# Wider source-offset table, one pick comparison per node chunk, and short Vector instructions spaced between the long ones in the two-layer GNN kernel

A Trainium2 kernel in raw Bass, reviewed for correctness before it was run.

## The reference

~~~python
import numpy as np
import jax
import jax.numpy as jnp
def _softmax(x, axis=-1):
    return jax.nn.softmax(x, axis=axis)
def _gelu(x):
    return jax.nn.gelu(x, approximate=True)
def _silu(x):
    return jax.nn.silu(x)
def _sigmoid(x):
    return jax.nn.sigmoid(x)
def _layernorm(x, axis=-1, eps=1e-05):
    m = jnp.mean(x, axis=axis, keepdims=True)
    v = jnp.var(x, axis=axis, keepdims=True)
    return (x - m) / jnp.sqrt(v + eps)
def _scatter_add(tgt, idx, src, axis=0):
    return tgt.at[idx].add(src)
def _segment_sum(src, seg, n):
    return jax.ops.segment_sum(src, seg, n)
kernel_name = 'mk_gnn_preln_d2_gnn_r8_0fe3b5'
def setup_inputs(seed: int=0):
    np.random.seed(seed)
    _w = jnp.asarray
    def _rec_inputs():
        import jax
        import jax.numpy as jnp
        _gk = jax.random.key(seed)
        x = -0.0005121 + 1.001 * jax.random.normal(jax.random.fold_in(_gk, 1), (6250, 64), jnp.float32)
        src = jax.random.randint(jax.random.fold_in(_gk, 2), (200000,), 0, 6250, jnp.int32)
        dst = jnp.minimum((6250 * jax.random.uniform(jax.random.fold_in(_gk, 3), (200000,)) ** 2.0).astype(jnp.int32), 49999)
        _o = jnp.argsort(dst, stable=True)
        src = src[_o]
        dst = dst[_o]
        edge_attr_64 = -2.25437e-05 + 0.999858 * jax.random.normal(jax.random.fold_in(_gk, 12), (200000, 64), jnp.float32)
        edge_weight = jax.random.uniform(jax.random.fold_in(_gk, 13), (200000,), jnp.float32, 0.0, 1)
        return (x, src, dst, edge_attr_64, edge_weight)
    x, src, dst, edge_attr_64, edge_weight = _rec_inputs()
    def _L0_gnn_setup():
        import jax, jax.numpy as jnp
        import numpy as np
        N_NODES = 6250
        N_EDGES = 100000
        D_IN = 64
        D_OUT = 64
        key = jax.random.key(seed)
        k_x, k_src, k_dst, k_w, k_b = jax.random.split(key, 5)
        x = jax.random.normal(k_x, (N_NODES, D_IN), dtype=jnp.float32)
        edge_src = jax.random.randint(k_src, (N_EDGES,), 0, N_NODES, dtype=jnp.int64)
        edge_dst = jax.random.randint(k_dst, (N_EDGES,), 0, N_NODES, dtype=jnp.int64)
        edge_w = jnp.ones((N_EDGES,), dtype=jnp.float32)
        W = jax.random.normal(k_w, (D_IN, D_OUT), dtype=jnp.float32) * (1.0 / np.sqrt(D_IN))
        b = jax.random.normal(k_b, (D_OUT,), dtype=jnp.float32) * 0.01
        return {'x': x, 'edge_src': edge_src, 'edge_dst': edge_dst, 'edge_w': edge_w, 'W': W, 'b': b}
    _L0_gnn_all = _L0_gnn_setup()
    _L0_gnn_in = {k: v for k, v in _L0_gnn_all.items() if k in ('W', 'b')}
    del _L0_gnn_all
    def _L1_gnn_setup():
        import jax, jax.numpy as jnp
        import numpy as np
        N_NODES = 12500
        N_EDGES = 125000
        D_NODE = 64
        D_EDGE = 64
        key = jax.random.key(seed)
        ks = jax.random.split(key, 8)
        node_features = jax.random.normal(ks[0], (N_NODES, D_NODE), dtype=jnp.float32)
        edge_features = jax.random.normal(ks[1], (N_EDGES, D_EDGE), dtype=jnp.float32)
        src = jax.random.randint(ks[2], (N_EDGES,), 0, N_NODES)
        tgt = jax.random.randint(ks[3], (N_EDGES,), 0, N_NODES)
        fan_msg = D_NODE + D_EDGE
        W_msg = jax.random.uniform(ks[4], (fan_msg, D_NODE), dtype=jnp.float32, minval=-1.0 / np.sqrt(fan_msg), maxval=1.0 / np.sqrt(fan_msg))
        b_msg = jnp.zeros((D_NODE,), dtype=jnp.float32)
        W_upd = jax.random.uniform(ks[5], (D_NODE, D_NODE), dtype=jnp.float32, minval=-1.0 / np.sqrt(D_NODE), maxval=1.0 / np.sqrt(D_NODE))
        b_upd = jnp.zeros((D_NODE,), dtype=jnp.float32)
        eps = jnp.zeros((1,), dtype=jnp.float32)
        return {'node_features': node_features, 'edge_features': edge_features, 'W_msg': W_msg, 'b_msg': b_msg, 'W_upd': W_upd, 'b_upd': b_upd, 'eps': eps, 'src': src, 'tgt': tgt}
    _L1_gnn_all = _L1_gnn_setup()
    _L1_gnn_in = {k: v for k, v in _L1_gnn_all.items() if k in ('W_msg', 'b_msg', 'W_upd', 'b_upd', 'eps')}
    del _L1_gnn_all
    return {'x': x, 'src': src, 'dst': dst, 'edge_attr_64': edge_attr_64, 'edge_weight': edge_weight, 'L0_gnn_W': _L0_gnn_in['W'], 'L0_gnn_b': _L0_gnn_in['b'], 'L1_gnn_W_msg': _L1_gnn_in['W_msg'], 'L1_gnn_b_msg': _L1_gnn_in['b_msg'], 'L1_gnn_W_upd': _L1_gnn_in['W_upd'], 'L1_gnn_b_upd': _L1_gnn_in['b_upd'], 'L1_gnn_eps': _L1_gnn_in['eps']}
def reference(x, src, dst, edge_attr_64, edge_weight, L0_gnn_W, L0_gnn_b, L1_gnn_W_msg, L1_gnn_b_msg, L1_gnn_W_upd, L1_gnn_b_upd, L1_gnn_eps):
    import jax
    import jax.numpy as jnp
    def _L0_gnn_ref(x, edge_src, edge_dst, edge_w, W, b):
        import jax, jax.numpy as jnp
        import numpy as np
        N_NODES = 6250
        N_EDGES = 100000
        D_IN = 64
        D_OUT = 64
        h = x @ W + b
        msgs = edge_w[:, None] * h[edge_src]
        agg = jax.ops.segment_sum(msgs, edge_dst, num_segments=N_NODES)
        deg = jax.ops.segment_sum(edge_w, edge_dst, num_segments=N_NODES)
        agg = agg / (deg[:, None] + 1e-06)
        return jax.nn.relu(agg)
    def _L1_gnn_ref(node_features, edge_features, W_msg, b_msg, W_upd, b_upd, eps, src, tgt):
        import jax, jax.numpy as jnp
        import numpy as np
        N_NODES = 12500
        N_EDGES = 125000
        D_NODE = 64
        D_EDGE = 64
        src_feats = node_features[src]
        msg_in = jnp.concatenate([src_feats, edge_features], axis=-1)
        messages = jax.nn.gelu(msg_in @ W_msg + b_msg)
        agg = jax.ops.segment_sum(messages, tgt, num_segments=node_features.shape[0])
        h = (1.0 + eps) * node_features + agg
        out = jax.nn.gelu(h @ W_upd + b_upd)
        return out
    h = jnp.maximum(_layernorm(x, axis=-1), 0.0)
    x = x + _L0_gnn_ref(h, src, dst, edge_weight, L0_gnn_W, L0_gnn_b)
    h = jnp.maximum(_layernorm(x, axis=-1), 0.0)
    x = x + _L1_gnn_ref(h, edge_attr_64, L1_gnn_W_msg, L1_gnn_b_msg, L1_gnn_W_upd, L1_gnn_b_upd, L1_gnn_eps, src, dst)
    return x
_drawn_inputs = setup_inputs
def setup_inputs(seed=0):
    import zlib
    import numpy as np
    out = dict(_drawn_inputs(seed))
    spreads = {'L1_gnn_b_msg': (0.0, 0.1), 'L1_gnn_b_upd': (0.0, 0.382)}
    factors = {'edge_weight': 3.58, 'L0_gnn_b': 8.0}
    for name, (base, spread) in spreads.items():
        noise = np.random.default_rng([zlib.crc32(name.encode()), seed]).standard_normal(out[name].shape)
        drawn = base * np.exp(spread * noise) if base else spread * noise
        out[name] = jnp.asarray(drawn.astype(out[name].dtype))
    for name, factor in factors.items():
        out[name] = (out[name] * factor).astype(out[name].dtype)
    return out
~~~

## The kernel before

This version passed the check below.

Parts that the change does not touch are left out, as marked.

~~~python
import concourse.bass as bass
from concourse import mybir
from contextlib import ExitStack
def two_layer_gnn(
    nc: bass.Bass,
    x: bass.AP,
    src: bass.AP,
    dst: bass.AP,
    edge_attr: bass.AP,
    edge_weight: bass.AP,
    W0: bass.AP,
    b0: bass.AP,
    W_msg: bass.AP,
    b_msg: bass.AP,
    W_upd: bass.AP,
    b_upd: bass.AP,
    eps: bass.AP,
    out: bass.AP,
):
    fp32 = mybir.dt.float32
    i32 = mybir.dt.int32
    u16 = mybir.dt.uint16
    i16 = mybir.dt.int16
    bf16 = mybir.dt.bfloat16
    u32 = mybir.dt.uint32
    ALU = mybir.AluOpType
    ACT = mybir.ActivationFunctionType
    AX = mybir.AxisListType
    N, D = x.shape
    E = src.shape[0]
    P = 128
    PN = 125
    KN = 5
    CHUNK = PN * KN
    NC = N // CHUNK
    assert NC * CHUNK == N
    J = 8
    G = P * J
    SLOTS = 4
    NG = -(-E // G)
    NG = -(-NG // SLOTS) * SLOTS
    BODIES = NG // SLOTS
    LAST = NG - 1
    assert (NG - 1) * G < E <= NG * G
    TWICE = NG * G - E
    assert TWICE % J == 0
    WIN = 128
    MAXW = -(-N // WIN)
    DA = D + 1
    HALF = (P, NG - P)
    LN_EPS = 1e-5
    DEG_EPS = 1e-6
    NK = NC * KN
    JG = J - 1
    EXTRA = 2
    JP = [[JG - (layer == 0 and s == EXTRA) for s in range(SLOTS)] for layer in range(2)]
    SPLIT = 3
    PAIRS = NG // 2
    PE2 = 2 * P
    PE3 = 3 * P
    h0_table = nc.dram_tensor("h0_table", (N, D), fp32, kind="Internal").ap()
    p1_table = nc.dram_tensor("p1_table", (N, D), fp32, kind="Internal").ap()
    last_src = nc.dram_tensor("last_src", (2, NG, P), u16, kind="Internal").ap()
    x_view = x.rearrange("(c p k) d -> p c (k d)", p=PN, k=KN)
    out_view = out.rearrange("(c p k) d -> p c (k d)", p=PN, k=KN)
    h0_view = h0_table.rearrange("(c p k) d -> p c (k d)", p=PN, k=KN)
    p1_view = p1_table.rearrange("(c p k) d -> p c (k d)", p=PN, k=KN)
    UC = 2
    UNITS = NC // UC
    UN = UC * KN
    UQ = UN // 2
    UD = UN * D
    BANK = 512
    assert UC * UNITS == NC and UQ == 5
    CONSTS = 7
    ctx = ExitStack()
    with ctx:
        def sb(name, shape, dt=fp32):
            return ctx.enter_context(nc.sbuf_tensor(name, shape, dt))
        def sem(name):
            return ctx.enter_context(nc.semaphore(name))
        ident = sb("ident", [P, P])
        iota_i = sb("iota_i", [P, WIN], i32)
        iota = sb("iota", [P, WIN])
        ones_row = sb("ones_row", [1, P])
        W0_sb = sb("W0_sb", [DA, DA])
        W1a_sb = sb("W1a_sb", [P, P])
        bm_bc = sb("bm_bc", [PN, D])
        W1b_sb = sb("W1b_sb", [P, P])
        Wu_sb = sb("Wu_sb", [DA, D])
        eps_sb = sb("eps_sb", [P, 1])
        scale1 = sb("scale1", [P, 1])
        node_i = sb("node_i", [PN, 1], i32)
        node_f = sb("node_f", [PN, 1])
        parts = sb("parts", [PN, NK, SPLIT * D], bf16)
        src_bc = sb("src_bc", [PN, 2, PE3], u16)
        src_off = sb("src_off", [PN, PE3], i16)
        pick_all = sb("pick_all", [P, NK * (PE3 + PE2)], bf16)
        pick = [pick_all[:, 0:NK * PE3].rearrange("p (n e) -> p n e", n=NK),
                pick_all[:, NK * PE3:].rearrange("p (n e) -> p n e", n=NK)]
        flat_f = pick_all[:, :].bitcast(fp32)
        flat_i = pick_all[:, :].bitcast(i32)
        def prep(flat, n):
            return flat[:, n * 2 * G:(n + 1) * 2 * G].rearrange("p (h e) -> p h e", h=2)
        src_raw, dst_raw = prep(flat_i, 0), prep(flat_i, 1)
        src_f, dst_f, w_raw = prep(flat_f, 2), prep(flat_f, 3), prep(flat_f, 4)
        src_last = sb("src_last", [P, 2, 2, P], u16)
        src_tab = sb("src_tab", [P, NG * J], u16)
        dw_tab = sb("dw_tab", [P, NG, 2, J])
        stat = sb("stat", [P, 2, 4])
        stat_i = sb("stat_i", [P, 2, 1], i32)
        row_f = sb("row_f", [1, 3, NG])
        minus_row = sb("minus_row", [1, NG])
        row_i = sb("row_i", [1, NG, 4], i32)
        base_bc = sb("base_bc", [P, NG])
        x_sb = sb("x_sb", [PN, NC, KN * D])
        h_sb = sb("h_sb", [PN, NC, KN * D])
        sq = sb("sq", [PN, 2, UC, KN * D])
        ln_m = sb("ln_m", [PN, 4, NK])
        ln_eps = sb("ln_eps", [PN, 1])
        deg = sb("deg", [PN, 2, UC, KN])
        sums_sb = sb("sums_sb", [DA, N + WIN])
        idx = sb("idx", [P, SLOTS, J], i32)
        rows = sb("rows", [P, SLOTS, J, DA])
        ea = sb("ea", [P, SLOTS, J * D])
        eT = sb("eT", [P, J // 2 * P])
        room = sb("room", [P, 4 * J * D])
        pre = room[:, 0:2 * J * D].rearrange("p (i e) -> p i e", i=2)
        msg = room[:, 2 * J * D:].rearrange("p (i e) -> p i e", i=2)
        wrows = room[:, 0:2 * J * DA].rearrange("p (i j f) -> p i j f", i=2, j=J)
        hT = room[:, 0:2 * UQ * PN].rearrange("p (i e) -> p i e", i=2)
        dw = sb("dw", [P, SLOTS, 2, J])
        onehot = sb("onehot", [P, 2, J, WIN])
        tick = sb("tick", [1, SLOTS])
        ps = ctx.enter_context(nc.psum_tensor("ps", [P, 8, 512], fp32))
        psW = [ps[:, 0, 0:WIN], ps[:, 7, 0:WIN]]
        psT = ps[:, 1, :]
        psM = ps[:, 2, :]
        psR = [ps[:, 3:5, :], ps[:, 5:7, :]]
        psU = [ps[:, 1 + 2 * i:3 + 2 * i, :] for i in range(2)]
        psN = [ps[:, 1 + i, :] for i in range(2)]
        psH = ps[:, 5:7, :]
        psP = [ps[:, 0, :], ps[:, 7, :]]
        psS = ps[:, 7, :]
        psG = [ps[:, 3 + i, 0:SPLIT * D] for i in range(2)]
        psX = ps[:, 5, 0:SPLIT * D]
        s_w = sem("weights_loaded")
        s_x = [sem(f"x_loaded{u}") for u in range(UNITS)]
        s_src = sem("src_loaded")
        s_dst = sem("dst_loaded")
        s_wt = sem("edge_weight_loaded")
        s_const = sem("constants_ready")
        s_zero = sem("buffers_set")
        s_identf = sem("identity_step")
        s_dvm = sem("edge_table_step")
        s_srcf = sem("src_is_float")
        s_dstf = sem("dst_is_float")
        s_tr = sem("edge_array_transposed")
        s_srct = sem("src_table_part")
        s_dwt = sem("target_weight_table_part")
        s_stats = sem("group_stats_ready")
        s_stat_t = sem("group_stats_transposed")
        s_rowf = sem("base_row_ready")
        s_base_ps = sem("base_broadcast")
        s_tables = sem("edge_tables_ready")
        s_ln = sem("layer_norm_step")
        s_sub = [sem("centred0"), sem("centred1")]
        s_sq = [sem("squared0"), sem("squared1")]
        s_var = [sem("variance0_ready"), sem("variance1_ready")]
        s_std = [sem("std0_ready"), sem("std1_ready")]
        s_h = [sem("h0_ready"), sem("h1_ready")]
        s_tabw = [sem(f"table{n}_written") for n in range(2)]
        s_agg = sem("sums0_multiplied")
        s_x1 = sem("x1_ready")
        s_ht = sem("h1_transposed")
        s_htc = sem("h1_T_copied")
        s_seed = sem("sums_seeded")
        s_scale = sem("scale_ready")
        s_ones = sem("sums_row_of_ones")
        s_last = sem("last_sources_ready")
        s_lastw = sem("last_sources_written")
        s_bc = [[sem(f"src_broadcast{n}_{i}") for i in range(2)] for n in range(2)]
        s_off = [sem("src_offset0_ready"), sem("src_offset1_ready")]
        s_pick = [sem("pick0_ready"), sem("pick1_ready")]
        s_picked = [sem("picked0"), sem("picked1")]
        s_prow = [sem("picked_rows0_ready"), sem("picked_rows1_ready")]
        s_half = sem("pick0_half_ready")
        s_xused = sem("extra_half_picked")
        s_xpicked = sem("extra_picked")
        s_xrow = sem("extra_rows_ready")
        s_hi = [sem("high_part0"), sem("high_part1")]
# ... lines 192 to 225 left out
        def nodes_of(n):
            c, k = n // KN, n % KN
            return sums_sb[0:D, c * CHUNK:(c + 1) * CHUNK].rearrange("f (p k) -> f k p", k=KN)[:, k, :]
        @block.sync
        def _(sp):
# ... lines 231 to 245 left out
            def load_bc(layer, q, i):
                v = last_src[1].rearrange("g e -> (g e)")[bass.ds(q * PE2, PE2)].rearrange("(a n) -> a n", a=1)
                sp.dma_start(src_bc[:, i, 0:PE2], v.to_broadcast([PN, PE2])).then_inc(s_bc[layer][i], 16)
                if layer == 0 and i == 0:
                    v = last_src[0].rearrange("g e -> (g e)")[bass.ds((q + EXTRA // 2) * PE2, P)].rearrange(
                        "(a n) -> a n", a=1)
                    sp.dma_start(src_bc[:, i, PE2:PE3], v.to_broadcast([PN, P])).then_inc(s_bc[layer][i], 16)
            for u in range(UNITS):
                sp.wait_ge(s_h[0], u + 1)
# ... lines 255 to 262 left out
            sp.wait_ge(s_const, CONSTS)
            sp.dma_start(W0_sb[0:D, 0:D], W0).then_inc(s_w, 16)
            sp.dma_start(W0_sb[D:DA, 0:D], b0.rearrange("(a n) -> a n", a=1)).then_inc(s_w, 16)
            sp.dma_start(bm_bc[:, :], b_msg.rearrange("(a n) -> a n", a=1).to_broadcast([PN, D])).then_inc(s_w, 16)
            for h in range(2):
                sp.dma_start(W1a_sb[h * D:(h + 1) * D, h * D:(h + 1) * D], W_msg[0:D, :]).then_inc(s_w, 16)
                sp.dma_start(W1b_sb[h * D:(h + 1) * D, h * D:(h + 1) * D], W_msg[D:2 * D, :]).then_inc(s_w, 16)
            sp.dma_start(Wu_sb[0:D, :], W_upd).then_inc(s_w, 16)
            sp.dma_start(Wu_sb[D:DA, :], b_upd.rearrange("(a n) -> a n", a=1)).then_inc(s_w, 16)
            sp.dma_start(eps_sb[:, :], eps.rearrange("(a n) -> a n", a=1).to_broadcast([P, 1])).then_inc(s_w, 16)
            def load_ea(g, s):
                at = E - G if isinstance(g, int) and g == LAST else g * G
                v = edge_attr[bass.ds(at, G), :].rearrange("(p j) d -> p (j d)", j=J)
                sp.dma_start(ea[:, s, :], v).then_inc(s_ea[s], 16)
            for s in range(SLOTS):
                load_ea(s, s)
            def next_bc(layer, b, s):
                sp.wait_ge(s_pick[layer], 2 * b + (s // 2 + 2))
                load_bc(layer, 2 * b + (s // 2 + 3), (s // 2 + 1) % 2)
            sp.wait_ge(s_pick[0], 1)
            load_bc(0, 2, 0)
            with sp.Fori(0, BODIES - 2) as b:
                for s in (0, 2):
                    next_bc(0, b, s)
            next_bc(0, BODIES - 2, 0)
            sp.wait_ge(s_pick[0], PAIRS)
            for i in range(2):
                load_bc(1, i, i)
            sp.wait_ge(s_pick[1], 1)
            load_bc(1, 2, 0)
            for u in range(UNITS):
                sp.wait_ge(s_tabc, u + 1)
                sp.dma_start(unit(p1_view, u), unit(h_sb, u)).then_inc(s_tabw[1], 16)
            with sp.Fori(0, BODIES - 2) as b:
                for s in range(SLOTS):
                    sp.wait_ge(s_et, b * SLOTS + (s + 1))
                    load_ea((b + 1) * SLOTS + s, s)
                    if s % 2 == 0:
                        next_bc(1, b, s)
            for s in range(SLOTS):
                sp.wait_ge(s_et, (BODIES - 2) * SLOTS + s + 1)
                load_ea((BODIES - 1) * SLOTS + s, s)
                if s == 0:
                    next_bc(1, BODIES - 2, 0)
            for c in range(0, NC, 2):
                sp.wait_ge(s_fin, c + 2)
                sp.dma_start(out_view[:, c:c + 2, :], h_sb[:, c:c + 2, :]).then_inc(s_out, 16)
            sp.wait_ge(s_out, NC // 2 * 16)
        @block.gpsimd
        def _(pool):
            nc.gpsimd.memset(ident[:, :], 0.0).then_inc(s_identf, 1)
            pool.wait_ge(s_identf, 1)
            nc.gpsimd.affine_select(out=ident[:, :], in_=ident[:, :], compare_op=ALU.not_equal, fill=1.0,
                                    base=0, pattern=[[-1, P]], channel_multiplier=1).then_inc(s_const, 1)
            nc.gpsimd.iota(iota_i[:, :], pattern=[[1, WIN]], base=0, channel_multiplier=0).then_inc(s_const, 1)
            nc.gpsimd.memset(rows[:, :, :, D:DA], 1.0).then_inc(s_const, 1)
            nc.gpsimd.iota(node_i[:, :], pattern=[[1, 1]], base=0,
                           channel_multiplier=KN).then_inc(s_const, 1)
            nc.gpsimd.memset(sums_sb[:, :], 0.0).then_inc(s_zero, 1)
            pool.wait_ge(s_src, 48)
            nc.gpsimd.tensor_copy(src_f[:, 0, :], src_raw[:, 0, :])
            nc.gpsimd.tensor_copy(src_f[0:HALF[1], 1, :], src_raw[0:HALF[1], 1, :]).then_inc(s_srcf, 1)
            pool.wait_ge(s_dst, 48)
            nc.gpsimd.tensor_copy(dst_f[:, 0, :], dst_raw[:, 0, :])
            nc.gpsimd.tensor_copy(dst_f[0:HALF[1], 1, :], dst_raw[0:HALF[1], 1, :]).then_inc(s_dstf, 1)
            for layer, table in ((0, h0_table), (1, p1_table)):
                if layer == 1:
                    pool.wait_ge(s_agg, UNITS)
                    nc.gpsimd.memset(sums_sb[D:DA, :], 1.0).then_inc(s_ones, 1)
                pool.wait_ge(s_tabw[layer], UNITS * 16)
                with pool.Fori(layer * BODIES + 1, (layer + 1) * BODIES + 1) as turn:
                    for s in range(SLOTS):
                        pool.wait_ge(s_const, CONSTS)
                        pool.wait_ge(s_idx[s], turn)
                        pool.wait_ge(s_used[s], turn)
                        for j in range(JP[layer][s]):
                            nc.gpsimd.indirect_dma_start(
                                out=rows[:, s, j, 0:D], out_offset=None, in_=table[:, :],
                                in_offset=bass.IndirectOffsetOnAxis(ap=idx[:, s, j:j + 1].bitcast(u32), axis=0),
                            ).then_inc(s_gat[s], 16)
        @block.scalar
        def _(act):
            def copy_dw(layer, g, slot):
                nc.scalar.copy(dw[:, slot, :, :].rearrange("p q j -> p (q j)"),
                               dw_tab[:, bass.ds(g, 1), :, :].rearrange("p a q j -> p (a q j)")).then_inc(s_dw[layer], 1)
            def copy_idx(g, s):
                nc.scalar.copy(idx[:, s, :], src_tab[:, bass.ds(g * J, J)]).then_inc(s_idx[s], 1)
            def square(layer, u):
                act.wait_ge(s_sub[layer], u + 1)
                if u >= 2:
                    act.wait_ge(s_var[layer], u - 1)
                nc.scalar.activation(sq[:, u % 2, :, :], unit(h_sb, u), ACT.Square).then_inc(s_sq[layer], 1)
            def root(layer, u):
                at = slice(u * UN, (u + 1) * UN)
                act.wait_ge(s_var[layer], u + 1)
                nc.scalar.activation(ln_m[:, 2, at], ln_m[:, 1, at], ACT.Sqrt, bias=ln_eps[:, 0:1],
                                     scale=1.0 / D).then_inc(s_std[layer], 1)
            def high(layer, u):
                nc.scalar.copy(split_to(u)[:, :, 0:D], rows3(unit(h_sb, u))).then_inc(s_hi[layer], 1)
            def middle(layer, u):
                act.wait_ge(s_rest[layer], u + 1)
                nc.scalar.copy(split_to(u)[:, :, D:2 * D], rows3(sq[:, u % 2, :, :])).then_inc(s_mid[layer], 1)
            def take(first, to, done):
                for half in range(2):
                    r = HALF[half]
                    act.wait_ge(s_tr, first + half + 1)
                    for m in range(2):
                        last = nc.scalar.copy(
                            to[:, 4 * m:4 * m + 4, half * P:half * P + r],
                            psR[half][:, m, :].rearrange("p (j g) -> p j g", g=P)[:, :, 0:r])
                    last.then_inc(done, 1)
            for u in range(UNITS + 1):
                if u < UNITS:
# ... lines 376 to 459 left out
            for s in range(SLOTS):
                message(BODIES - 1, s)
                if s < 2:
                    copy_dw(1, NG - SLOTS + s + 2, s + 2)
            for c in range(NC):
                act.wait_ge(s_fin_mm, c + 1)
                nc.scalar.activation(h_sb[:, c, :], psN[c % 2][0:PN, 0:KN * D], ACT.Gelu_apprx_tanh).then_inc(s_fin_g, 1)
        @block.tensor
        def _(pe):
            pe.wait_ge(s_const, CONSTS)
            def turn(a, half, to):
                r = HALF[half]
                v = a[0:r, half, :].rearrange("r (p j) -> r j p", j=J)
                for j in range(J):
                    last = nc.tensor.transpose(to[:, j // 4, (j % 4) * P:(j % 4) * P + r],
# ... lines 475 to 479 left out
            pe.wait_ge(s_stats, 1)
            for half in range(2):
                r = HALF[half]
                for q in range(2):
                    last = nc.tensor.transpose(psS[0:1, q * 256 + half * P:q * 256 + half * P + r],
                                               stat[0:r, half, q * 3:q * 3 + 1], ident[0:r, 0:r])
            last.then_inc(s_stat_t, 1)
            pe.wait_ge(s_dstf, 1)
# ... lines 488 to 494 left out
            pe.wait_ge(s_wt, 48)
            for half in range(2):
                pe.wait_ge(s_dwt, half + 1)
                turn(w_raw, half, psR[half])
            def gather(layer, b, s, shift):
                g = b * SLOTS + (s + shift)
# ... lines 501 to 503 left out
                if shift:
                    pe.wait_ge(s_prow[layer], g)
                for n in range(NK):
                    last = nc.tensor.matmul(psG[(s + shift) % 2], pick[(s + shift) // 2 % 2][0:PN, n, at:at + P],
                                            parts[:, n, :], start=(n == 0), stop=(n == NK - 1))
                last.then_inc(s_picked[layer], 1)
            def extra(q):
                for n in range(q * NK // 4, (q + 1) * NK // 4):
                    last = nc.tensor.matmul(psX, pick[0][0:PN, n, PE2:PE3], parts[:, n, :],
                                            start=(n == 0), stop=(n == NK - 1))
                return last
            def next_extra(b, s, last_body):
# ... lines 516 to 560 left out
            def sums_product(sums, c, W, width, to):
                v = sums[:, c * CHUNK:(c + 1) * CHUNK].rearrange("f (p k) -> f k p", k=KN)
                for k in range(KN):
                    last = nc.tensor.matmul(to[0:PN, k * width:(k + 1) * width], v[:, k, :], W,
                                            start=True, stop=True)
# ... lines 566 to 628 left out
            pe.wait_ge(s_acc[1], NG + 2)
            for c in range(NC):
                if c >= 2:
                    pe.wait_ge(s_fin_g, c - 1)
                sums_product(sums_sb, c, Wu_sb[:, :], D, psN[c % 2]).then_inc(s_fin_mm, 1)
        @block.vector
        def _(dve):
# ... lines 636 to 654 left out
            def centre(layer, u):
                step(nc.vector.tensor_reduce(m(0, u), rows3(unit(x_sb, u)), AX.X, ALU.add))
                nc.vector.scalar_tensor_tensor(out=rows3(unit(h_sb, u)), in0=mb(0, u), scalar=-1.0 / D,
                                               in1=rows3(unit(x_sb, u)), op0=ALU.mult,
                                               op1=ALU.add).then_inc(s_sub[layer], 1)
            def variance(layer, u):
                dve.wait_ge(s_sq[layer], u + 1)
                nc.vector.tensor_reduce(m(1, u), rows3(sq[:, u % 2, :, :]), AX.X, ALU.add).then_inc(s_var[layer], 1)
            def normed(layer, u):
                dve.wait_ge(s_std[layer], u + 1)
                step(nc.vector.reciprocal(m(3, u), m(2, u)))
                nc.vector.scalar_tensor_tensor(out=rows3(unit(h_sb, u)), in0=rows3(unit(h_sb, u)), scalar=0.0,
                                               in1=mb(3, u), op0=ALU.max, op1=ALU.mult).then_inc(s_h[layer], 1)
            def rest(layer, u):
                dve.wait_ge(s_hi[layer], u + 1)
                if u >= 2:
                    dve.wait_ge(s_parts[layer], u - 1)
                nc.vector.tensor_tensor(rows3(sq[:, u % 2, :, :]), rows3(unit(h_sb, u)), split_to(u)[:, :, 0:D],
                                        ALU.subtract).then_inc(s_rest[layer], 1)
            def low(layer, u):
                dve.wait_ge(s_mid[layer], u + 1)
                nc.vector.tensor_tensor(split_to(u)[:, :, 2 * D:3 * D], rows3(sq[:, u % 2, :, :]),
                                        split_to(u)[:, :, D:2 * D], ALU.subtract).then_inc(s_parts[layer], 1)
            for u in range(UNITS + 2):
                if u < UNITS:
                    dve.wait_ge(s_x[u], 16)
                    centre(0, u)
                if u >= 2:
                    normed(0, u - 2)
                if 1 <= u <= UNITS:
                    variance(0, u - 1)
            dve.wait_ge(s_const, CONSTS)
            meta(nc.vector.tensor_copy(iota[:, :], iota_i[:, :]))
            meta(nc.vector.tensor_copy(node_f[:, :], node_i[:, :]))
            meta(nc.vector.memset(minus_row[:, :], -1.0))
            dve.wait_ge(s_dstf, 1)
            for half in range(2):
                r = HALF[half]
                nc.vector.tensor_reduce(stat[0:r, half, 0:1], dst_f[0:r, half, :], AX.X, ALU.min)
                meta(nc.vector.tensor_reduce(stat[0:r, half, 1:2], dst_f[0:r, half, :], AX.X, ALU.max))
                meta(nc.vector.tensor_tensor(stat[0:r, half, 2:3], stat[0:r, half, 1:2], stat[0:r, half, 0:1],
                                             ALU.subtract))
                meta(nc.vector.tensor_copy(stat_i[0:r, half, :], stat[0:r, half, 2:3]))
                meta(nc.vector.tensor_scalar(stat_i[0:r, half, :], stat_i[0:r, half, :], 7, None,
                                             ALU.logical_shift_right))
                last = nc.vector.tensor_scalar_add(stat[0:r, half, 3:4], stat_i[0:r, half, :], 1.0)
            last.then_inc(s_stats, 1)
            dve.wait_ge(s_stat_t, 1)
            meta(nc.vector.tensor_copy(row_f[:, 0:2, :],
                                       psS[0:1, :].rearrange("a (q g) -> a q g", q=2)[:, :, 0:NG]))
            nc.vector.tensor_tensor_scan(row_f[:, 2, :], row_f[:, 1, :], minus_row[:, :], 0.0,
                                         ALU.add, ALU.add).then_inc(s_rowf, 1)
            dve.wait_ge(s_rowf, 1)
            meta(nc.vector.scalar_tensor_tensor(out=row_f[:, 2, :], in0=row_f[:, 2, :], scalar=1.0,
                                                in1=row_f[:, 1, :], op0=ALU.add, op1=ALU.subtract))
            meta(nc.vector.tensor_copy(row_i[:, :, 0:3].rearrange("a g q -> a q g"), row_f[:, :, :]))
            rest(0, 0)
            rest(0, 1)
            dve.wait_ge(s_base_ps, 1)
            meta(nc.vector.tensor_copy(base_bc[:, :], psS[:, 0:NG]))
            dve.wait_ge(s_dwt, 2)
            meta(nc.vector.tensor_tensor(dw_tab[:, :, 0, :], dw_tab[:, :, 0, :],
                                         base_bc[:, :].unsqueeze(2).to_broadcast([P, NG, J]), ALU.subtract))
            nc.vector.memset(dw_tab[0:TWICE // J, LAST, 0, :], -1e6).then_inc(s_tables, 1)
            def onehots(slot, done):
                for j in range(J):
                    last = nc.vector.tensor_scalar(onehot[:, slot % 2, j, :], iota[:, :], dw[:, slot, 0, j:j + 1],
                                                   None, ALU.is_equal)
                last.then_inc(done, 1)
            def first_onehots(layer, b, s, shift):
                dve.wait_ge(s_dw[layer], b * SLOTS + (s + shift + 1))
                onehots((s + shift) % SLOTS, s_oh[layer])
            def width(layer, i):
                return PE3 if layer == 0 and i == 0 else PE2
            def offsets(layer, i, turn, q):
                w = width(layer, i)
                dve.wait_ge(s_bc[layer][i], turn * (32 if w == PE3 else 16))
                nc.vector.tensor_scalar(src_off[:, 0:w], src_bc[:, i, 0:w], node_f[:, 0:1], None,
                                        ALU.subtract).then_inc(s_off[layer], 1)
                dve.wait_ge(s_off[layer], q + 1)
            def pick_half(layer, i, half):
                w = width(layer, i)
                for n in range(half * NK // 2, (half + 1) * NK // 2):
                    last = nc.vector.tensor_scalar(pick[i][0:PN, n, 0:w], src_off[:, 0:w],
                                                   float(n // KN * CHUNK + n % KN), None, ALU.is_equal)
                if half == 1:
                    last.then_inc(s_pick[layer], 1)
                return last
            def next_pick(layer, b, s):
                if s % 2:
                    dve.wait_ge(s_picked[layer], b * SLOTS + (s + 1))
                    dve.wait_ge(s_pick[layer], 2 * b + (s + 3) // 2)
                    if layer == 0 and s == 1:
                        dve.wait_ge(s_xused, b + 1)
                    offsets(layer, (s + 3) // 2 % 2, b + ((s + 3) // 4 + 1), 2 * b + (s + 3) // 2)
                    last = pick_half(layer, (s + 3) // 2 % 2, 0)
                    if layer == 0 and s == 1:
                        last.then_inc(s_half, 1)
                else:
                    pick_half(layer, (s // 2 + 1) % 2, 1)
            def second_pick(layer):
                dve.wait_ge(s_pick[layer], 1)
                offsets(layer, 1, 1, 1)
                pick_half(layer, 1, 0)
            def picked_rows(layer, b, s, shift):
                slot = (s + shift) % SLOTS
                dve.wait_ge(s_picked[layer], b * SLOTS + (s + shift + 1))
                nc.vector.tensor_reduce(rows[:, slot, JG, 0:D], psG[slot % 2].rearrange("p (q d) -> p d q", q=SPLIT),
                                        AX.X, ALU.add).then_inc(s_prow[layer], 1)
            def extra_rows(b):
                dve.wait_ge(s_xpicked, b + 1)
                nc.vector.tensor_reduce(rows[:, EXTRA, JG - 1, 0:D], psX.rearrange("p (q d) -> p d q", q=SPLIT),
                                        AX.X, ALU.add).then_inc(s_xrow, 1)
            def windows_of(b, s):
                g = b * SLOTS + s
                base = dve.value_load(row_i[0:1, bass.ds(g, 1), 0], min_val=0, max_val=N - 1)
                count = dve.value_load(row_i[0:1, bass.ds(g, 1), 1], min_val=1, max_val=MAXW)
                return base, count
            def sums(layer, b, s, width, base, count):
                g = b * SLOTS + s
                par = s % 2
                dve.wait_ge(s_win[layer], b * SLOTS + (s + 1))
                dve.wait_ge(s_acc[layer], b * SLOTS + (s + 2))
                to = sums_sb[0:width, bass.ds(base, WIN)]
                nc.vector.tensor_tensor(to, to, psW[par][0:width, :], ALU.add).then_inc(s_acc[layer], 1)
                with dve.If(count > 1):
                    before = dve.value_load(row_i[0:1, bass.ds(g, 1), 2], min_val=0, max_val=MAXW * NG)
                    dve.wait_ge(s_acc[layer], b * SLOTS + (s + 3))
                    dve.sem_inc(s_passed, 1)
                    with dve.Fori(0, count - 1) as i:
                        k = before + i + 1
                        nc.vector.tensor_scalar_add(dw[:, s, 0, :], dw[:, s, 0, :],
                                                    -float(WIN)).then_inc(s_more_dw[layer], 1)
                        dve.wait_ge(s_more_dw[layer], k)
                        onehots(s, s_more_oh[layer])
                        dve.wait_ge(s_more_win[layer], k)
                        at_node = nc.s_assert_within(base + i * WIN + WIN, 0, N - 1, skip_runtime_bounds_check_because=(
                            "a group has just enough windows to reach its greatest target, which is below N"))
                        to = sums_sb[0:width, bass.ds(at_node, WIN)]
                        nc.vector.tensor_tensor(to, to, psW[par][0:width, :], ALU.add).then_inc(s_more_acc[layer], 1)
                        dve.wait_ge(s_more_acc[layer], k)
                nc.vector.memset(tick[:, s:s + 1], 0.0).then_inc(s_done, 1)
# ... lines 797 to 808 left out
            def first(b, last_body):
                for s in range(SLOTS):
                    if not (last_body and s == SLOTS - 1):
                        first_onehots(0, b, s, 1)
                    if not last_body or s == 0:
                        next_pick(0, b, s)
                    base, count = windows_of(b, s)
                    if not (last_body and s == SLOTS - 1):
                        picked_rows(0, b, s, 1)
# ... lines 818 to 826 left out
                    elif last_body and s == 3:
                        dve.wait_ge(s_picked[0], NG)
                        second_pick(1)
                    sums(0, b, s, DA, base, count)
            with dve.Fori(0, BODIES - 1) as b:
                first(b, False)
            first(BODIES - 1, True)
            def residual(u):
                dve.wait_ge(s_agg, u + 1)
                agg = psU[u % 2][0:PN, :, 0:KN * DA].rearrange("p c (k f) -> p c k f", f=DA)
                xu = unit(x_sb, u).rearrange("p c (k d) -> p c k d", d=D)
                hu = unit(h_sb, u).rearrange("p c (k d) -> p c k d", d=D)
                step(nc.vector.tensor_scalar_add(deg[:, 0, :, :], agg[:, :, :, D], DEG_EPS))
                step(nc.vector.reciprocal(deg[:, 1, :, :], deg[:, 0, :, :]))
                step(nc.vector.tensor_tensor(hu, agg[:, :, :, 0:D],
                                             deg[:, 1, :, :].unsqueeze(3).to_broadcast([PN, UC, KN, D]), ALU.mult))
                nc.vector.scalar_tensor_tensor(out=xu, in0=hu, scalar=0.0, in1=xu,
                                               op0=ALU.max, op1=ALU.add).then_inc(s_x1, 1)
                dve.wait_ge(s_x1, u + 1)
            def table_rows(u):
                dve.wait_ge(s_tab, u + 1)
                flat = unit(h_sb, u).rearrange("p c e -> p (c e)")
                for i, (lo, hi) in enumerate(((0, BANK), (BANK, UD))):
                    last = nc.vector.tensor_tensor(
                        flat[:, lo:hi].rearrange("p (t d) -> p t d", d=D),
                        psP[i][0:PN, 0:hi - lo].rearrange("p (t d) -> p t d", d=D),
                        bm_bc[:, :].unsqueeze(1).to_broadcast([PN, (hi - lo) // D, D]), ALU.add)
                last.then_inc(s_tabc, 1)
            dve.wait_ge(s_w, 16 * 10)
# ... lines 856 to 873 left out
            def message_sum(b, s, shift):
# ... lines 875 to 880 left out
                nc.vector.tensor_tensor(pre[:, slot % 2, :].rearrange("p (j d) -> p j d", d=D),
                                        psM.rearrange("p (j d) -> p j d", d=D), rows[:, slot, :, 0:D],
                                        ALU.add).then_inc(s_used[slot], 1)
            first_onehots(1, 0, 0, 0)
            picked_rows(1, 0, 0, 0)
            message_sum(0, 0, 0)
            def second(b, last_body):
                for s in range(SLOTS):
                    if not (last_body and s == SLOTS - 1):
                        first_onehots(1, b, s, 1)
                    if not last_body or s == 0:
                        next_pick(1, b, s)
                    base, count = windows_of(b, s)
                    if not (last_body and s == SLOTS - 1):
                        picked_rows(1, b, s, 1)
                        message_sum(b, s, 1)
                    sums(1, b, s, D, base, count)
            with dve.Fori(0, BODIES - 1) as b:
                second(b, False)
            second(BODIES - 1, True)
            for c in range(NC):
                dve.wait_ge(s_fin_g, c + 1)
                nc.vector.tensor_tensor(h_sb[:, c, :], h_sb[:, c, :], x_sb[:, c, :], ALU.add).then_inc(s_fin, 1)
_INS = ["x", "src", "dst", "edge_attr_64", "edge_weight", "L0_gnn_W", "L0_gnn_b", "L1_gnn_W_msg",
        "L1_gnn_b_msg", "L1_gnn_W_upd", "L1_gnn_b_upd", "L1_gnn_eps"]
_OUTS = [((6250, 64), "float32")]
def kernel(**inputs):
# ... lines 908 to 913 left out
    for name in _INS:
        a = _np.ascontiguousarray(inputs[name])
        arrays[f"in_{name}_dram"] = a
        args.append(nc.dram_tensor(f"in_{name}_dram", a.shape, _mybir.dt.from_np(a.dtype), kind="ExternalInput").ap())
    for i, (shape, dtype) in enumerate(_OUTS):
        dt = _mybir.dt.from_np(_np.dtype(dtype))
        args.append(nc.dram_tensor(f"out_{i}_dram", shape, dt, kind="ExternalOutput").ap())
# ... lines 921 to 925 left out
~~~

## The change

The pick matrices are built with fewer, longer Vector instructions. Offsets are kept for all five node residues (`src_off[:, k, :]`), so one `tensor_scalar` comparison fills five rows of `pick` for a whole chunk instead of one row. Long two-port Vector instructions keep GpSimd off the shared SBUF port, so a tiny `tensor_reduce` (`one_port`) is placed between groups of them. This lets descriptor generation for the indirect gathers proceed.

~~~diff
--- before.py
+++ after.py
@@ -89,13 +89,13 @@
         W1b_sb = sb("W1b_sb", [P, P])
         Wu_sb = sb("Wu_sb", [DA, D])
         eps_sb = sb("eps_sb", [P, 1])
         scale1 = sb("scale1", [P, 1])
-        node_i = sb("node_i", [PN, 1], i32)
-        node_f = sb("node_f", [PN, 1])
+        node_i = sb("node_i", [PN, KN], i32)
+        node_f = sb("node_f", [PN, KN])
         parts = sb("parts", [PN, NK, SPLIT * D], bf16)
         src_bc = sb("src_bc", [PN, 2, PE3], u16)
-        src_off = sb("src_off", [PN, PE3], i16)
+        src_off = sb("src_off", [PN, KN, PE3], i16)
         pick_all = sb("pick_all", [P, NK * (PE3 + PE2)], bf16)
         pick = [pick_all[:, 0:NK * PE3].rearrange("p (n e) -> p n e", n=NK),
                 pick_all[:, NK * PE3:].rearrange("p (n e) -> p n e", n=NK)]
         flat_f = pick_all[:, :].bitcast(fp32)
@@ -131,8 +131,9 @@
         hT = room[:, 0:2 * UQ * PN].rearrange("p (i e) -> p i e", i=2)
         dw = sb("dw", [P, SLOTS, 2, J])
         onehot = sb("onehot", [P, 2, J, WIN])
         tick = sb("tick", [1, SLOTS])
+        pause = sb("pause", [1, 1])
         ps = ctx.enter_context(nc.psum_tensor("ps", [P, 8, 512], fp32))
         psW = [ps[:, 0, 0:WIN], ps[:, 7, 0:WIN]]
         psT = ps[:, 1, :]
         psM = ps[:, 2, :]
@@ -315,9 +316,9 @@
             nc.gpsimd.affine_select(out=ident[:, :], in_=ident[:, :], compare_op=ALU.not_equal, fill=1.0,
                                     base=0, pattern=[[-1, P]], channel_multiplier=1).then_inc(s_const, 1)
             nc.gpsimd.iota(iota_i[:, :], pattern=[[1, WIN]], base=0, channel_multiplier=0).then_inc(s_const, 1)
             nc.gpsimd.memset(rows[:, :, :, D:DA], 1.0).then_inc(s_const, 1)
-            nc.gpsimd.iota(node_i[:, :], pattern=[[1, 1]], base=0,
+            nc.gpsimd.iota(node_i[:, :], pattern=[[1, KN]], base=0,
                            channel_multiplier=KN).then_inc(s_const, 1)
             nc.gpsimd.memset(sums_sb[:, :], 0.0).then_inc(s_zero, 1)
             pool.wait_ge(s_src, 48)
             nc.gpsimd.tensor_copy(src_f[:, 0, :], src_raw[:, 0, :])
@@ -715,29 +716,39 @@
             dve.wait_ge(s_dwt, 2)
             meta(nc.vector.tensor_tensor(dw_tab[:, :, 0, :], dw_tab[:, :, 0, :],
                                          base_bc[:, :].unsqueeze(2).to_broadcast([P, NG, J]), ALU.subtract))
             nc.vector.memset(dw_tab[0:TWICE // J, LAST, 0, :], -1e6).then_inc(s_tables, 1)
+            def one_port():
+                nc.vector.tensor_reduce(pause[:, :], minus_row[:, 0:2], AX.X, ALU.add)
             def onehots(slot, done):
                 for j in range(J):
+                    if j == J // 2:
+                        one_port()
                     last = nc.vector.tensor_scalar(onehot[:, slot % 2, j, :], iota[:, :], dw[:, slot, 0, j:j + 1],
                                                    None, ALU.is_equal)
                 last.then_inc(done, 1)
+                one_port()
             def first_onehots(layer, b, s, shift):
                 dve.wait_ge(s_dw[layer], b * SLOTS + (s + shift + 1))
                 onehots((s + shift) % SLOTS, s_oh[layer])
             def width(layer, i):
                 return PE3 if layer == 0 and i == 0 else PE2
             def offsets(layer, i, turn, q):
                 w = width(layer, i)
                 dve.wait_ge(s_bc[layer][i], turn * (32 if w == PE3 else 16))
-                nc.vector.tensor_scalar(src_off[:, 0:w], src_bc[:, i, 0:w], node_f[:, 0:1], None,
-                                        ALU.subtract).then_inc(s_off[layer], 1)
+                for k in range(KN):
+                    last = nc.vector.tensor_scalar(src_off[:, k, 0:w], src_bc[:, i, 0:w], node_f[:, k:k + 1], None,
+                                                   ALU.subtract)
+                last.then_inc(s_off[layer], 1)
+                one_port()
                 dve.wait_ge(s_off[layer], q + 1)
             def pick_half(layer, i, half):
                 w = width(layer, i)
-                for n in range(half * NK // 2, (half + 1) * NK // 2):
-                    last = nc.vector.tensor_scalar(pick[i][0:PN, n, 0:w], src_off[:, 0:w],
-                                                   float(n // KN * CHUNK + n % KN), None, ALU.is_equal)
+                for c in range(half * NC // 2, (half + 1) * NC // 2):
+                    if c % (NC // 2) in (2, 4):
+                        one_port()
+                    last = nc.vector.tensor_scalar(pick[i][0:PN, c * KN:(c + 1) * KN, 0:w], src_off[:, :, 0:w],
+                                                   float(c * CHUNK), None, ALU.is_equal)
                 if half == 1:
                     last.then_inc(s_pick[layer], 1)
                 return last
             def next_pick(layer, b, s):
~~~

## The check

The check is the build for the chip, then a run in the instruction-level simulator with its race detector on. The run must end, and the outputs must be finite and agree with the reference within bounds. The ways it can end:

A. it passes
B. a data race: two accesses to the same memory (SBUF, PSUM or DRAM) that nothing orders, a PSUM bank conflict among them
C. a semaphore race: a wait that different increments can meet, or an increment or clear that is not ordered with a wait and can change what the wait sees
D. deadlock or hang: instructions wait on each other for ever, whether the build finds the cycle, the simulator stops, or the run times out
E. NaN or inf turns up in an output or on the way
F. wrong values: finite, but they differ from the reference by more than the check allows
G. a read of memory that was never written or still holds another tile's data, or an access out of bounds
H. the build refuses the kernel: no space, an operand or instruction that the hardware rules do not allow, or a check of the builder such as low-precision accumulation
I. the chip stops the program with an error

## The review, before the run

**Index arithmetic.** `iota(node_i, pattern=[[1, KN]], channel_multiplier=KN)` gives 5p+k. Row n = 5c+k of `pick` is therefore true when src − (5p+k) = 625c. The old test was src − 5p = 625c+k, which is the same. Offsets lie in −624..6249, exact in i16 and in fp32. Safe.

**Coverage.** `range(half * NC // 2, (half + 1) * NC // 2)` gives c = 0..4 and 5..9, so n = 0..24 and 25..49 as before. Output `[125, 5, w]` and input `src_off[:, :, 0:w]` agree for w = 384 and w = 256. Safe.

**Space.** `src_off` grows from 768 to 3840 bytes per partition. Summing the visible tensors gives about 208,700 bytes plus small padding. The Trainium skill's SBUF page leaves about 208 KiB (212,992 bytes) usable. It fits with roughly 4 KB spare.

**`src_off` ordering.** Five writes precede one increment of `s_off`. The increment sits on the last write, and `dve.wait_ge(s_off[layer], q + 1)` stands before the comparisons. Reuse is still held by `dve.wait_ge(s_pick[layer], 2 * b + (s + 3) // 2)`, or by `s_pick >= 1` in `second_pick`. Safe.

**Semaphore counts.** `s_off` and `s_pick` still rise once per pair, `s_half` once per body except the last, and `s_oh` once per group. `last` is always a `tensor_scalar`, never the pause, so each signal still covers the real data. No wait value changes, so no new deadlock appears.

**`src_bc` reuse.** SP reloads it after `s_pick`, which comes after all five offset reads. Safe.

**`pick` against PE.** `s_picked` and `s_xused` still guard the rewrite. Safe.

**`one_port` operands.** `minus_row` is initialised under `meta` before the first call and no visible line rewrites it. The `[1,2]` to `[1,1]` reduction has the same form as the `stat` reductions. Its value is never consumed, so numerics cannot change.

**`pause` output.** This is the place that deserves the least trust. Every call writes the same four bytes, with no `then_inc` and no wait. In `onehots` the sequence is:
- four comparisons;
- a write of `pause`;
- four more comparisons, the last incrementing `done`;
- another write of `pause`.

No Vector wait lies between the two writes. The increment of `done` follows the first write, but Vector does not wait on it before the second. `pick_half` repeats the pattern at c%5 = 2 and 4, with two comparisons between and no wait. In `offsets` the pause precedes the wait on `s_off`, but the increment being awaited precedes that pause, so the wait does not cover it.

Program order alone must therefore order these write-after-write pairs. The rest of the kernel does not rely on that:
- `rest` waits on Vector's own `s_parts` before rewriting `sq`.
- `offsets` is preceded by Vector's own `s_pick`.
- The subtract on `dw_tab` is wrapped in `meta` before the overlapping `memset`.
- The other dummy target, `tick[:, s:s+1]`, has one column per slot, so a column returns only four groups later.

No visible older line has an unguarded same-engine overlap on Vector. The Trainium skill's VectorE page says the drain between Vector instructions does not make a same-engine read-after-write safe without a semaphore or an intervening Vector instruction. It does not settle write-after-write. On silicon, two in-order writes of an unread scalar are harmless. A detector that counts an instruction as finished only once a semaphore has been observed would report the second `pause` write. The first such pair falls in the first `onehots` or `pick_half` call.

If the detector accepts in-order writes from one engine, nothing else found here stops the kernel. A rotating column with a matching wait, or an increment and wait on each pause, would close the question.

Chances: A 42%, B 51%, C 1%, D 1%, E 0.5%, F 1.5%, G 1%, H 1.5%, I 0.5%.

Forecast: B.

## The result

The version failed with a data race.

~~~text
RaceCondition: Single-core race (core 0)
WRITE(pause) without proper synchronization with prior op WRITE(pause) which is DVE instruction #69, but this WRITE is only synchronized with DVE instructions through #68.
Prior Instruction I-3510 : DVE TensorReduce out=[dt.float32@pause_set:[[1, 1], [1, 1]]] in=[dt.float32@minus_row_set:[[196, 1], [1, 2]]] op=AluOpType.add axis=AxisListType.X 
Current Instruction I-3514 : DVE TensorReduce out=[dt.float32@pause_set:[[1, 1], [1, 1]]] in=[dt.float32@minus_row_set:[[196, 1], [1, 2]]] op=AluOpType.add axis=AxisListType.X 
~~~

## The repair

A later version passed the same check. Against the failing version:

~~~diff
--- before.py
+++ after.py
@@ -67,18 +67,19 @@
     p1_view = p1_table.rearrange("(c p k) d -> p c (k d)", p=PN, k=KN)
     UC = 2
     UNITS = NC // UC
     UN = UC * KN
     UQ = UN // 2
     UD = UN * D
     BANK = 512
     assert UC * UNITS == NC and UQ == 5
     CONSTS = 7
+    PAUSES = 160
     ctx = ExitStack()
     with ctx:
         def sb(name, shape, dt=fp32):
             return ctx.enter_context(nc.sbuf_tensor(name, shape, dt))
         def sem(name):
             return ctx.enter_context(nc.semaphore(name))
         ident = sb("ident", [P, P])
         iota_i = sb("iota_i", [P, WIN], i32)
         iota = sb("iota", [P, WIN])
@@ -126,19 +127,19 @@
         eT = sb("eT", [P, J // 2 * P])
         room = sb("room", [P, 4 * J * D])
         pre = room[:, 0:2 * J * D].rearrange("p (i e) -> p i e", i=2)
         msg = room[:, 2 * J * D:].rearrange("p (i e) -> p i e", i=2)
         wrows = room[:, 0:2 * J * DA].rearrange("p (i j f) -> p i j f", i=2, j=J)
         hT = room[:, 0:2 * UQ * PN].rearrange("p (i e) -> p i e", i=2)
         dw = sb("dw", [P, SLOTS, 2, J])
         onehot = sb("onehot", [P, 2, J, WIN])
         tick = sb("tick", [1, SLOTS])
-        pause = sb("pause", [1, 1])
+        pause = sb("pause", [1, PAUSES])
         ps = ctx.enter_context(nc.psum_tensor("ps", [P, 8, 512], fp32))
         psW = [ps[:, 0, 0:WIN], ps[:, 7, 0:WIN]]
         psT = ps[:, 1, :]
         psM = ps[:, 2, :]
         psR = [ps[:, 3:5, :], ps[:, 5:7, :]]
         psU = [ps[:, 1 + 2 * i:3 + 2 * i, :] for i in range(2)]
         psN = [ps[:, 1 + i, :] for i in range(2)]
         psH = ps[:, 5:7, :]
         psP = [ps[:, 0, :], ps[:, 7, :]]
@@ -711,20 +712,22 @@
             meta(nc.vector.tensor_copy(row_i[:, :, 0:3].rearrange("a g q -> a q g"), row_f[:, :, :]))
             rest(0, 0)
             rest(0, 1)
             dve.wait_ge(s_base_ps, 1)
             meta(nc.vector.tensor_copy(base_bc[:, :], psS[:, 0:NG]))
             dve.wait_ge(s_dwt, 2)
             meta(nc.vector.tensor_tensor(dw_tab[:, :, 0, :], dw_tab[:, :, 0, :],
                                          base_bc[:, :].unsqueeze(2).to_broadcast([P, NG, J]), ALU.subtract))
             nc.vector.memset(dw_tab[0:TWICE // J, LAST, 0, :], -1e6).then_inc(s_tables, 1)
+            pauses = iter(range(PAUSES))
             def one_port():
-                nc.vector.tensor_reduce(pause[:, :], minus_row[:, 0:2], AX.X, ALU.add)
+                at = next(pauses)
+                nc.vector.tensor_reduce(pause[:, at:at + 1], minus_row[:, 0:2], AX.X, ALU.add)
             def onehots(slot, done):
                 for j in range(J):
                     if j == J // 2:
                         one_port()
                     last = nc.vector.tensor_scalar(onehot[:, slot % 2, j, :], iota[:, :], dw[:, slot, 0, j:j + 1],
                                                    None, ALU.is_equal)
                 last.then_inc(done, 1)
                 one_port()
             def first_onehots(layer, b, s, shift):
~~~

## Which parts matter

Each of these was run through the same check:

- only the part of the repair at lines 76 to 76 (from `ctx = ExitStack()`) of the failing version: failed with a data race, as before
- the repair without its part at lines 135 to 135 (from `pause = sb("pause", [1, 1])`) of the failing version: was refused by the build ("IndexError: slice (Some(1), Some(2), None) for dimension 1 is out of range [0, 1] for [1, 1] /   line 636, in two_layer_gnn: @block.vector /   line 817, in _: pick_half(0, 0, 0)")
- the repair without its part at lines 720 to 721 (from `def one_port():`) of the failing version: was refused by the build ("AssertionError: tensor_reduce output free size mismatch: expected 1 elements per partition for axis=X, but output has 160 elements. Input shape: (1, 2), output shape: (1, 160) /   line 636, in two_layer_gnn: @block.vector /   line 814, in _: offsets(0, 0, 1, 0)")

## Why

The fault is in `one_port`. Every call writes the same element, `nc.vector.tensor_reduce(pause[:, :], minus_row[:, 0:2], AX.X, ALU.add)`. No call carries an increment, so a wait can cover the write only through the increment of a later Vector instruction. Between the two reported writes no such wait stands. Vector's program order is the only thing between them, and the race detector does not take that as an order.

The pair in the message can be counted out. The two build refusals show the order of the first calls. Without the change to `one_port`, the build stops at its first use, inside `offsets(0, 0, 1, 0)`. Without the wider tensor, it stops at column 1, the second use, inside `pick_half(0, 0, 0)`. So the first two writes of `pause` come from these two calls.

Vector's instruction order there is as follows:
- `offsets` issues five subtracts, and the last one increments `s_off`.
- `one_port()` writes `pause`.
- `dve.wait_ge(s_off[layer], q + 1)` follows.
- `pick_half` issues the comparisons for c = 0 and c = 1.
- At c = 2, `one_port()` writes `pause` again.

The wait reaches back to the fifth subtract and no further. The first pause comes directly after that subtract. The message says the same: the prior write is "DVE instruction #69", while the later one "is only synchronized with DVE instructions through #68". So #68 fits the fifth subtract and #69 fits the pause in `offsets`. The names I-3510 and I-3514 are four apart. That fits the wait and two comparisons standing between the pauses, if the wait takes a number of its own, which nothing printed confirms.

The repair gives each call of `one_port` a column of its own. `next(pauses)` runs while the kernel is built, so each call in the Python text as unrolled takes the next index, and `pause[:, at:at + 1]` no longer overlaps its neighbour. A call inside a `dve.Fori` body writes its column again on every trip. By then Vector has met waits that cover the earlier write. In the inner loop of `sums`, for example, `dve.wait_ge(s_more_dw[layer], k)` waits on an increment issued after the previous trip's pauses. The passing run shows that the detector reports no column.

The runs of parts decide which lines count. `PAUSES = 160` alone leaves the race as before. The wider `pause` and the indexed `one_port` are each refused by the build without the other in place. The cure is therefore the column per call. The wider tensor and the constant make room for it.

The repair adds no order between pauses. It removes the shared address, so the reported conflict is really gone. Since `pause` is never read, no output value depended on it.

The wider `node_i`, the five-row `src_off` and the comparison per chunk are unchanged by the repair in the later version that passed. They play no part in the fault.

The evidence leaves some points open. Only the first conflicting pair is reported. The pairs inside `onehots` and between c = 2 and c = 4 would very likely be reported too, but this was not run. How many of the 160 columns are used is not shown. A small rotating set of columns, or an increment and a wait on each pause, was not run.

## On a chip

Probably only the checker objects: both writes store the same sum of two elements of `minus_row`, and nothing reads `pause`, so either order leaves the outputs unchanged. This rests on the code shown; the Trainium skill's VectorE page warns about an unguarded same-engine read after write, and no read of `pause` exists here.

## The review in hindsight

The review named the cause and chose the right letter. The deciding step was to follow the dummy output as a buffer like any other: "Every call writes the same four bytes, with no `then_inc` and no wait." It also saw that in `offsets` "the increment being awaited precedes that pause, so the wait does not cover it", which fits the gap between #68 and #69. Comparing with older same-engine rewrites, which are guarded by Vector's own semaphores, turned a doubt into a forecast.

One real flaw is the placing of the pair: "The first such pair falls in the first `onehots` or `pick_half` call." The pair spans two calls, the pause of `offsets` and the one at c = 2 of `pick_half`. The review's own remark on `offsets` already pointed there, since `pick_half` follows directly in `next_pick` and `second_pick`.

## What to carry to other kernels

Treat a scratch output that nobody reads as a buffer when instructions are added for timing or spacing: check that two writes of it on Vector have between them a wait that covers the first write or an explicit drain, or that they go to separate addresses. Check which instruction carries the increment, because here the detector took Vector's wait to cover Vector's work up to that instruction and not the one issued just after it. When each call gets its own slot at build time, check that a loop body returning to the slot first passes a wait that covers the earlier write, or an explicit drain.
